# A change to a kernel

A Trainium2 kernel in raw Bass. Each change is traced through the code before it is run; then its result is given, and at the end why.

## The inputs

From the reference program:

~~~python
kernel_name = 'mk_seq_preln_d1_jaxref_r4_a7e169'
~~~

The reference program's inputs, by name, type and shape:

~~~text
L0_attn_x: float32 [4, 512, 512]
L0_attn_w_qkv: float32 [512, 1536]
L0_attn_w_out: float32 [512, 512]
L0_attn_ln_scale: float32 [32]
L0_attn_ln_bias: float32 [32]
L0_ffn_gate_weight: float32 [16, 512]
L0_ffn_expert_bias: float32 [16]
L0_ffn_gate_proj: float32 [16, 256, 512]
L0_ffn_up_proj: float32 [16, 256, 512]
L0_ffn_down_proj: float32 [16, 512, 256]
L0_ffn_shared_gate: float32 [256, 512]
L0_ffn_shared_up: float32 [256, 512]
L0_ffn_shared_down: float32 [512, 256]
~~~

## The kernel

This version passes the check below. Parts that the changes do not touch are left out, as marked.

~~~python
from contextlib import ExitStack
import numpy as np
import concourse.bass as bass
from concourse import mybir
F32 = mybir.dt.float32
F16 = mybir.dt.float16
I32 = mybir.dt.int32
ALU = mybir.AluOpType
ACT = mybir.ActivationFunctionType
AX_X = mybir.AxisListType.X
P = 128
B, N, E = 4, 512, 512
H, D = 16, 32
HG = P // D
NG = H // HG
T = B * N
MB = N // P
EC = E // P
NX, TOPK, NGR, GTOP = 16, 4, 4, 2
GSZ = NX // NGR
FF = 256
FC = FF // P
ROUTE_SCALE = 2.5
EPS = 1e-5
TB = T // P
RT = T * TOPK // P + NX
NT = TB + RT
WC = 32
XW = E + WC
XS, WS = 1024.0, 256.0
HMAX = 4096.0
NC6 = EC + FC
HC = NC6 // 2
PIECE = HC * E // 2
JB = T // P
NCOL = NX * JB
CH = NCOL // P
NEG = 1.0e30
class Tile:
    def __init__(self, r, lo):
        self.r, self.lo, self.par = r, lo, lo % 2
    def at(self, d=0):
        return self.lo + d if self.r is None else self.r * 2 + (self.lo + d)
    def plus(self, d):
        return Tile(self.r, self.lo + d)
    def uses(self, d=0):
        return self.lo // 2 + 1 + d if self.r is None else self.r + (self.lo // 2 + 1 + d)
    def is_(self, n):
        return self.r is None and self.lo == n
    def below(self, n):
        return self.r is None and self.lo < n
    def shared(self):
        return self.lo < TB
def tile_pairs(eng, lo, hi, step):
    with eng.Fori(0, (hi - lo) // 2) as r:
        step(Tile(r, lo))
        step(Tile(r, lo + 1))
def constants():
    c = {}
# ... lines 60 to 71 left out
    c["tie16"] = np.tile((e[None, :] < e[:, None]).reshape(1, NX * NX), (P, 1))
    g = np.arange(NGR)
    c["tie4"] = np.tile((g[None, :] < g[:, None]).reshape(1, NGR * NGR), (P, 1))
    c["iota"] = np.tile(np.arange(NCOL)[None, :], (P, 1))
# ... lines 76 to 82 left out
def build(nc, x, w_qkv, w_out, ln_scale, ln_bias, gate_w, expert_bias, w_experts, cst, out):
    ctx = ExitStack()
    with ctx:
        sb = lambda n, s, d=F32: ctx.enter_context(nc.sbuf_tensor(n, s, d))
        sem = lambda n: ctx.enter_context(nc.semaphore(n))
        x1_dram = nc.dram_tensor("x1_scratch", [TB, P, E], F32, kind="Internal").ap()
        xn_dram = nc.dram_tensor("xn_scratch", [T + P, XW], I32, kind="Internal").ap()
        w16_dram = nc.dram_tensor("w16_scratch", [(NX + 1) * P, 2, NC6, E], F16, kind="Internal").ap()
        EW = EC * 2 * FF
        arena = sb("arena", [P, (NX + 1) * EW])
        EARLY = 5
        SPLIT = 3
# ... lines 95 to 98 left out
        def over(shape):
            n = int(np.prod(shape))
            a = arena[:, top[0]:top[0] + n]
            top[0] += n
            assert top[0] <= (NX + 1) * EW
            return a.rearrange("p (a b) -> p a b", a=shape[0]) if len(shape) == 2 else a
        gu = arena[:].bitcast(F16).rearrange("p (e h c n) -> p e h c n", e=NX + 1, h=2, c=EC)
        wqkv = over([EC, 3 * E])
# ... lines 107 to 112 left out
        C = {k: sb("c_" + k, [P, v.shape[1]]) for k, v in cst.items()}
# ... lines 114 to 122 left out
        seen = sb("seen", [P, MB + 1, NX])
        row_id = sb("row_id", [P, RT], I32)
        expert_id = sb("expert_id", [P, RT], I32)
        oh4 = sb("oh4", [P, MB * TOPK * NX])
        tmp4 = sb("tmp4", [P, MB])
        tile_hot = sb("tile_hot", [P, CH, RT])
        d16, d16i, d2 = sb("d16", [P, 2, NX]), sb("d16i", [P, 2, NX], I32), sb("d2", [P, 3, CH])
        free = sb("free", [P, RT])
        att = ExitStack()
        sa = lambda n, s, d=F32: att.enter_context(nc.sbuf_tensor(n, s, d))
        xin = sa("xin", [P, MB, E])
        vtok = sa("vtok", [P, MB, E])
        qkn = sa("qkn", [P, 2 * E])
        s_p4 = sa("s_p4", [P, 2, HG, N])
        t1, t2 = s_sq[:, 0:2, :].rearrange("p j n -> p (j n)"), s_sq[:, 2:4, :].rearrange("p j n -> p (j n)")
        xn2 = s_p4[:, 0]
        x2T = s_p4[:, 1, 0:2, :].rearrange("p j (c n) -> p j c n", c=EC)
        ra = sa("ra", [P, MB * TOPK, P], F16)
        rb = sa("rb", [P, MB * TOPK, NCOL], F16)
        cmp = rb[:].rearrange("p i n -> p (i n)").bitcast(F32)
        cmp1, cmp2 = cmp[:, 0:MB * NX * NX], cmp[:, MB * NX * NX:2 * MB * NX * NX]
        st = sa("st", [P, MB, 6])
        mv = sa("mv", [P, MB, 2])
        sd = sa("sd", [P, MB])
        hs = sa("hs", [P, 3, 2 * H])
        rec = qkn[:, 0:N]
        xn16 = vtok[:].rearrange("p m e -> p (m e)").bitcast(F16).rearrange("p (m h e) -> p m h e", m=MB, h=2)
        attT = xnT
        sc, bi, mb, rank, ws = (sa(n, [P, MB, NX]) for n in ("sc", "bi", "mb", "rank", "ws"))
        sel = sa("sel", [P, MB, NX])
        gp = sa("gp", [P, 8, MB * NGR * 2])
        ek = sa("ek", [P, MB, TOPK])
        ki = sa("ki", [P, 3, MB * TOPK], I32)
        kf = sa("kf", [P, 2, MB * TOPK])
        tok4 = sa("tok4", [P, MB])
        att.close()
        moe = ExitStack()
        sm = lambda n, s, d=F32: moe.enter_context(nc.sbuf_tensor(n, s, d))
        xg = sm("xg", [P, 2, XW], I32)
        x1r = sm("x1r", [P, 2, E])
        wd = sm("wd", [P, 2, 2, FC, E], F16)
        xgT = sm("xgT", [P, 2, 2 * EC, P], F16)
        sg = sm("sg", [P, 2, FF])
        hh = sm("hh", [P, 2, FF])
        h16 = sm("h16", [P, 2, 2, FF], F16)
        hsc = sm("hsc", [P, 2, 4])
        hT = sm("hT", [P, 2, 2 * FC, P], F16)
        yy = sm("yy", [P, 2, E])
        gidx = sm("gidx", [P, 2], I32)
        sidx = sm("sidx", [P, 1], I32)
        wr = sm("wr", [P, 2])
        moe.close()
        bank = [ctx.enter_context(nc.psum_tensor(f"bank{i}", [P, 512], F32)) for i in range(8)]
        quad = lambda bk: bk[:].rearrange("p (c n) -> p c n", c=4)
        oct16 = lambda bk: bk[:].bitcast(F16).rearrange("p (c n) -> p c n", c=8)
        consts_in, wqkv_in, wout_in, experts_in = map(sem, ("consts_in", "wqkv_in", "wout_in", "experts_in"))
        stage_in = [sem("stage_in0"), sem("stage_in1")]
        halves_out = [sem("halves_out0"), sem("halves_out1")]
        hi_done, lo_done, xhi_done, xn16_ready, up_used = map(sem, (
            "hi_done", "lo_done", "xhi_done", "xn16_ready", "up_used"))
        xin_in, xres_in, x1_out, xn2_out = map(sem, ("xin_in", "xres_in", "x1_out", "xn2_out"))
        memset_done = sem("memset_done")
        var1, std1, xn_ready = sem("var1"), sem("std1"), sem("xn_ready")
        xT_ps, xT_sb, qkv_ps = sem("xT_ps"), sem("xT_sb"), sem("qkv_ps")
        rope_parts, rotated, mean_ready, centred, squares, hvar, hstd, hrstd, qkn_ready = map(sem, (
            "rope_parts", "rotated", "mean_ready", "centred", "squares", "hvar", "hstd", "hrstd", "qkn_ready"))
        v_sb, qkT_ps, qkT_sb = sem("v_sb"), sem("qkT_ps"), sem("qkT_sb")
        scores_ps, sq_done, p4_done, p4_masked, pv_done, att_done = map(sem, (
            "scores_ps", "sq_done", "p4_done", "p4_masked", "pv_done", "att_done"))
        proj_ps, x1_ready, var2, std2, xn2_ready = map(sem, ("proj_ps", "x1_ready", "var2", "std2", "xn2_ready"))
        x2T_ps, x2T_sb, logits_ps, scores_sig, sel_ready, pos_ps, ab_ready, tab_ps = map(sem, (
            "x2T_ps", "x2T_sb", "logits_ps", "scores_sig", "sel_ready", "pos_ps", "ab_ready", "tab_ps"))
        count_ps, tiles_known, ids_ps, ids_ready = map(sem, (
            "count_ps", "tiles_known", "ids_ps", "ids_ready"))
        weights_ready, weights_out, zeros_out, weights_here = map(sem, (
            "weights_ready", "weights_out", "zeros_out", "weights_here"))
        chain = sem("chain")
        xg_in = [sem("xg_in0"), sem("xg_in1")]
        rows_in = [sem("rows_in0"), sem("rows_in1")]
        wd_in = [sem("wd_in0"), sem("wd_in1")]
        added = sem("added")
        gT_ps, gT_sb, gu_ps, silu_done, h_ready, hT_ps, hT_sb, y_ps, y_sb = map(sem, (
            "gT_ps", "gT_sb", "gu_ps", "silu_done", "h_ready", "hT_ps", "hT_sb", "y_ps", "y_sb"))
        x1r_in = [sem("x1r_in0"), sem("x1r_in1")]
        fin_out = [sem("fin_out0"), sem("fin_out1")]
        NCST = len(cst) + 6
        block = ctx.enter_context(nc.Block())
        FIRST = 9
        def all_tiles(eng, step, routing):
            for t in range(FIRST):
                step(Tile(None, t))
                routing(t)
            tile_pairs(eng, FIRST, TB - 1, step)
            for t in range(TB - 1, TB + 3):
                step(Tile(None, t))
            tile_pairs(eng, TB + 3, NT - 1, step)
            step(Tile(None, NT - 1))
        @block.sync
        def _(sp):
            sp.dma_start(xin[:], x[0]).then_inc(xin_in, 16)
            for k, v in cst.items():
                sp.dma_start(C[k][:], v).then_inc(consts_in, 16)
            for j in range(HG):
                if j < 2:
                    sp.dma_start(ln_s[64 * j:64 * j + 64, :], ln_scale[64 * j:64 * j + 64, :]).then_inc(consts_in, 16)
                else:
                    sp.dma_start(ln_b[64 * j - 128:64 * j - 64, :], ln_bias[64 * j - 128:64 * j - 64, :]).then_inc(consts_in, 16)
            sp.dma_start(gwT[:], gate_w).then_inc(consts_in, 16)
            sp.dma_start(ebias[:], expert_bias).then_inc(consts_in, 16)
            sp.dma_start(wqkv, w_qkv).then_inc(wqkv_in, 16)
            sp.dma_start(xres[:], x[0]).then_inc(xres_in, 16)
            sp.dma_start(wout, w_out).then_inc(wout_in, 16)
            sp.wait_ge(memset_done, 1)
            zeros = s_p4[:, 0, 0:2, :].rearrange("p j n -> p (j n)")
            sp.dma_start(xn_dram[T:T + P, :], zeros[:, 0:XW].bitcast(I32)).then_inc(weights_out, 16)
            sp.dma_start(out[T:T + P, :], zeros[:, 0:E]).then_inc(zeros_out, 16)
            def load_half(n):
                if n >= 2:
                    sp.wait_ge(lo_done, 2 * (n - 1))
                e, j = divmod(n, 2)
                sp.dma_start(stage[:, j], w_experts[e][:, j]).then_inc(stage_in[j], 16)
            def store_half(n):
                sp.wait_ge(lo_done, 2 * (n + 1))
                e, j = divmod(n, 2)
                sp.dma_start(w16_dram[e * P:e * P + P, :, HC * j:HC * j + HC, :].rearrange("p h c n -> p h (c n)"),
                             halves[:, j]).then_inc(halves_out[j], 16)
            def load_expert(e):
                sp.dma_start(gu[:, bass.ds(e, 1)].rearrange("p a h c n -> p (a h) (c n)"),
                             w16_dram[bass.ds(e * P, P), :, 0:EC, :].rearrange("p h c n -> p h (c n)")
                             ).then_inc(experts_in, 16)
            def store_weights(b):
                sp.wait_ge(weights_ready, b + 1)
                sp.dma_start(xn_dram[N * b:N * b + N, E:XW].rearrange("(m p) e -> p m e", p=P),
                             wrow[:].bitcast(I32)).then_inc(weights_out, 16)
            NH = 2 * (NX + 1)
            load_half(0)
            load_half(1)
            for b in range(B):
# ... lines 261 to 275 left out
                sp.dma_start(xn_dram[N * b:N * b + N, 0:E].rearrange("(m p) e -> p m e", p=P),
                             xn16.rearrange("p m h e -> p m (h e)").bitcast(I32)).then_inc(xn2_out, 16)
                if b + 1 < B:
                    sp.wait_ge(x1_out, 16 * (b + 1))
                    sp.dma_start(xres[:], x[b + 1]).then_inc(xres_in, 16)
            def load_rows(t):
                k = t.par
                if not t.below(2):
                    sp.wait_ge(gT_ps, t.at(-1))
                sp.dma_start(xg[:, k, 0:E], xn_dram[bass.ds(t.at() * P, P), 0:E]).then_inc(rows_in[k], 16)
            def load_residual(t):
                sp.dma_start(x1r[:, t.par], x1_dram[bass.ds(t.at(), 1)].rearrange("m p e -> p (m e)")
                             ).then_inc(x1r_in[t.par], 16)
            def store_result(t):
                sp.wait_ge(y_sb, t.at(1))
                sp.dma_start(out[bass.ds(t.at() * P, P), :], yy[:, t.par]).then_inc(fin_out[t.par], 16)
            def load_down(t):
                k = t.par
                if not t.below(2):
                    sp.wait_ge(y_ps, t.at(-1))
                e = 0 if t.shared() else sp.value_load(expert_id[0:1, bass.ds(t.at(-TB), 1)], min_val=0, max_val=NX)
                sp.dma_start(wd[:, k].rearrange("p h c n -> p h (c n)"),
                             w16_dram[bass.ds(e * P, P), :, EC:NC6, :].rearrange("p h c n -> p h (c n)")
                             ).then_inc(wd_in[k], 16)
            def shared_step(t):
                if not t.is_(TB - 2):
                    load_rows(t.plus(2))
                if not t.is_(0):
                    store_result(t.plus(-1))
                    load_residual(t.plus(1))
            def shared_and_expert(t):
                shared_step(t)
                load_expert(t.at(EARLY - 1))
# ... lines 309 to 311 left out
            for t in range(2):
                load_rows(Tile(None, t))
                load_down(Tile(None, t))
                load_residual(Tile(None, t))
            for n in range(NH - 2, NH):
                store_half(n)
            shared_step(Tile(None, 0))
            for j in range(2):
                sp.wait_ge(halves_out[j], 16 * (NX + 1))
            LATE = NX + 1 - EARLY
            tile_pairs(sp, 1, 1 + LATE, shared_and_expert)
            store_weights(B - 1)
            for t in range(1 + LATE, TB - 1):
                shared_step(Tile(None, t))
            sp.wait_ge(ids_ready, 1)
            load_down(Tile(None, TB))
            for t in range(TB - 2, TB):
                store_result(Tile(None, t))
            load_down(Tile(None, TB + 1))
            tile_pairs(sp, TB + 2, NT, load_down)
        @block.tensor
        def _(pe):
            pe.wait_ge(consts_in, 16 * NCST)
            pe.wait_ge(memset_done, 1)
            def transposed_rows(b, src, ready, m, done, copied):
                pe.wait_ge(ready, b * MB + (m + 1))
                if m >= 2:
                    pe.wait_ge(copied, b * MB + (m - 1))
                for c in range(EC):
                    mm = pe.transpose(quad(bank[4 + m % 2])[:, c], src[:, m, c * P:c * P + P], ident)
                mm.then_inc(done, 1)
            def qkv(b, m):
                pe.wait_ge(xT_sb, b * MB + (m + 1))
                for w in range(3):
                    if m:
                        pe.wait_ge(*((rope_parts, b * MB + m) if w < 2 else (v_sb, b * MB + m)))
                    for c in range(EC):
                        mm = pe.matmul(bank[w][:], xnT[:, c, m * P:m * P + P], wqkv[:, c, w * E:w * E + E],
                                       start=(c == 0), stop=(c == EC - 1))
                    mm.then_inc(qkv_ps, 1)
            def qk_transposes(b, m):
                pe.wait_ge(qkn_ready, b * MB + (m + 1))
                if m:
                    pe.wait_ge(qkT_sb, b * (2 * MB) + 2 * m)
                for w in range(2):
                    for g in range(NG):
                        mm = pe.transpose(quad(bank[6 + w])[:, g], qkn[:, w * E + g * P:w * E + g * P + P], ident)
                    mm.then_inc(qkT_ps, 1)
            def logits(b, m):
                pe.wait_ge(x2T_sb, b * MB + (m + 1))
                for c in range(EC):
                    mm = pe.matmul(bank[3][:, m * NX:m * NX + NX], x2T[:, m % 2, c, :], gwT[:, c, :],
                                   start=(c == 0), stop=(c == EC - 1))
                if m == MB - 1:
                    mm.then_inc(logits_ps, 1)
            def places(b, bk=bank[4]):
                pe.wait_ge(sel_ready, b + 1)
                for m in range(MB):
                    o = bk[:, m * NX:m * NX + NX]
                    pe.matmul(o, C["before"][:], sel[:, m, :], start=True, stop=False)
                    mm = pe.matmul(o, ones[:], seen[:, m, :], start=False, stop=True)
                mm.then_inc(pos_ps, 1)
            def table(b, bk=bank[5]):
                pe.wait_ge(ab_ready, b + 1)
                for h in range(CH):
                    for i in range(MB * TOPK):
                        mm = pe.matmul(bk[:, h * P:h * P + P], rb[:, i, h * P:h * P + P], ra[:, i, :],
                                       start=(i == 0), stop=(i == MB * TOPK - 1))
                mm.then_inc(tab_ps, 1)
            def sequence(b, before):
# ... lines 382 to 403 left out
                for i in range(NG * MB + 1):
                    if i == 0 and before is not None:
                        pe.wait_ge(scores_sig, b)
                    if i < NG * MB:
                        g, kb = divmod(i, MB)
                        for j in range(HG):
# ... lines 410 to 412 left out
                            pe.matmul(bank[j][:, 0:N - P * kb], kT[r, g, P * kb:P * kb + P], qT[r, g, P * kb:N],
                                      start=True, stop=True).then_inc(scores_ps, 1)
                    if i:
                        g, kb = divmod(i - 1, MB)
                        if kb == 0 and g:
                            pe.wait_ge(att_done, b * NG + g)
                        for j in range(HG):
# ... lines 420 to 422 left out
                            pe.matmul(bank[6][r, P * kb:N], vtok[:, kb, (g * HG + j) * D:(g * HG + j) * D + D], p4,
                                      start=(kb == 0), stop=(kb == MB - 1), skip_group_check=True)
                            mm = pe.matmul(bank[7][r, P * kb:N], ones[:, 0:D], p4,
                                           start=(kb == 0), stop=(kb == MB - 1), skip_group_check=True)
                        mm.then_inc(pv_done, 1)
                    if before is not None:
# ... lines 429 to 447 left out
            def gather_T(t):
                k = t.par
                if t.shared():
                    pe.wait_ge(rows_in[k], t.uses() * 16)
                else:
                    pe.wait_ge(xg_in[k], t.plus(-TB).uses() * 16)
                if not t.below(2):
                    pe.wait_ge(gT_sb, t.at(-1))
                for c in range(2 * EC):
                    mm = pe.transpose(oct16(bank[k])[:, c], xg[:, k, 0:E].bitcast(F16)[:, c * P:c * P + P], ident16[:])
                mm.then_inc(gT_ps, 1)
            def gate_up(t, e, chunks):
                k = t.par
                for c in chunks:
                    for xh, wh in ((0, 0), (0, 1), (1, 0)):
                        w = gu[:, 0, wh, c, :] if e is None else gu[:, bass.ds(e, 1), wh, c, :]
                        mm = pe.matmul(bank[2 + k][:], xgT[:, k, xh * EC + c, :], w,
                                       start=(c == 0 and xh + wh == 0), stop=(c == EC - 1 and xh == 1))
                return mm
            def hidden_T(t):
                k = t.par
                pe.wait_ge(h_ready, t.at(1))
                if not t.below(1):
                    pe.wait_ge(hT_sb, t.at())
                for c in range(2 * FC):
                    mm = pe.transpose(oct16(bank[4])[:, c], h16[:, k, c // FC, (c % FC) * P:(c % FC) * P + P], ident16[:])
                mm.then_inc(hT_ps, 1)
            def down(t):
                k = t.par
                pe.wait_ge(hT_sb, t.at(1))
                pe.wait_ge(wd_in[k], 16 if t.shared() else t.plus(-TB).uses(1) * 16)
                if not t.below(2):
                    pe.wait_ge(y_sb, t.at(-1))
                for c in range(FC):
                    for hh_, wh in ((0, 0), (0, 1), (1, 0)):
                        mm = pe.matmul(bank[5 + k][:], hT[:, k, hh_ * FC + c, :], wd[:, k, wh, c, :],
                                       start=(c == 0 and hh_ + wh == 0), stop=(c == FC - 1 and hh_ == 1))
                mm.then_inc(y_ps, 1)
            def step(t):
                e = None if t.shared() else pe.value_load(expert_id[0:1, bass.ds(t.at(-TB), 1)], min_val=0, max_val=NX)
                if t.is_(TB):
                    pe.wait_ge(experts_in, 16 * (NX + 1))
                if not t.is_(NT - 1):
                    gather_T(t.plus(1))
                pe.wait_ge(gT_sb, t.at(1))
                if not t.below(2):
                    pe.wait_ge(h_ready, t.at(-1))
                gate_up(t, e, range(EC - 1))
                if not t.is_(0):
                    hidden_T(t.plus(-1))
                gate_up(t, e, range(EC - 1, EC)).then_inc(gu_ps, 1)
                if not t.is_(0):
                    down(t.plus(-1))
            def routing(t):
                if t == 2:
# ... lines 503 to 505 left out
                elif t == 6:
                    pe.wait_ge(sel_ready, B + 1)
                    pe.matmul(bank[7][:, 0:NX], ones[:], seen[:, 0, :], start=True, stop=True).then_inc(count_ps, 1)
                elif t == 7:
                    pe.wait_ge(tiles_known, 1)
                    for h in range(CH):
                        pe.matmul(bank[7][:, 0:RT], slot_tab[:, h, :], tile_hot[:, h, :], start=(h == 0), stop=(h == CH - 1))
                    for h in range(CH):
                        mm = pe.matmul(bank[7][:, RT:2 * RT], C["col_id"][:, h * P:h * P + P], tile_hot[:, h, :],
                                       start=(h == 0), stop=(h == CH - 1))
                    mm.then_inc(ids_ps, 1)
                    pe.wait_ge(ids_ready, 1)
            pe.wait_ge(experts_in, 16 * EARLY)
            gather_T(Tile(None, 0))
            all_tiles(pe, step, routing)
            hidden_T(Tile(None, NT - 1))
            down(Tile(None, NT - 1))
        @block.scalar
        def _(act):
            act.wait_ge(consts_in, 16 * NCST)
            act.wait_ge(memset_done, 1)
            def split_hi(j, q):
                a = slice(q * PIECE, q * PIECE + PIECE)
                act.activation(halves[:, j, 0, a], stage[:, j, a], ACT.Copy, scale=WS).then_inc(hi_done, 1)
            def split_next(b, i):
                j, q = i // 2 % 2, i % 2
                if q == 0:
                    act.wait_ge(stage_in[j], b * (16 * MB) + 16 * (i // 4 + 1))
                    if i >= 4 or not isinstance(b, int):
                        act.wait_ge(halves_out[j], b * (16 * MB) + 16 * (i // 4))
                split_hi(j, q)
            def copy_rows(b, m):
                act.wait_ge(x2T_ps, b * MB + (m + 1))
                act.activation(x2T[:, m % 2], quad(bank[4 + m % 2]), ACT.Copy).then_inc(x2T_sb, 1)
            def gate_scores(b):
                act.wait_ge(logits_ps, b + 1)
                act.activation(sc[:].rearrange("p m e -> p (m e)"), bank[3][:, 0:MB * NX], ACT.Sigmoid).then_inc(scores_sig, 1)
            def qkT(b, m):
                for w, dst in enumerate((qT, kT)):
                    act.wait_ge(qkT_ps, b * (2 * MB) + (2 * m + w + 1))
                    act.activation(dst[:, :, m * P:m * P + P], quad(bank[6 + w]), ACT.Identity,
                                   bias=ln_b[:, 0:1], scale=ln_s[:, 0:1]).then_inc(qkT_sb, 1)
            def deviation(n):
                act.wait_ge(var1, n)
                act.activation(sd[:], mv[:, :, 1], ACT.Sqrt, bias=eps[:, 0:1]).then_inc(std1, 1)
# ... lines 551 to 595 left out
            def copy_hidden(t):
                k = t.par
                act.wait_ge(hT_ps, t.at(1))
                if not t.below(2):
                    act.wait_ge(y_ps, t.at(-1))
                act.activation(hT[:, k], oct16(bank[4])[:, 0:2 * FC], ACT.Copy).then_inc(hT_sb, 1)
            def copy_T(t):
                k = t.par
                act.wait_ge(gT_ps, t.at(1))
                if not t.below(2):
                    act.wait_ge(gu_ps, t.at(-1))
                act.activation(xgT[:, k], oct16(bank[k]), ACT.Copy).then_inc(gT_sb, 1)
            def step(t):
                k = t.par
                if not t.is_(NT - 1):
                    copy_T(t.plus(1))
                if not t.is_(0):
                    copy_hidden(t.plus(-1))
                act.wait_ge(gu_ps, t.at(1))
                if not t.below(2):
                    act.wait_ge(up_used, t.at(-1))
                act.activation(sg[:, k], bank[2 + k][:, 0:FF], ACT.Silu, scale=1.0 / (XS * WS)).then_inc(silu_done, 1)
            copy_T(Tile(None, 0))
            all_tiles(act, step, lambda t: None)
            copy_hidden(Tile(None, NT - 1))
        @block.gpsimd
        def _(pool):
            pool.memset(ones[:], 1.0)
            pool.memset(seen[:, 0, :], 0.0)
            pool.memset(slot_tab[:], 0.0)
            pool.memset(wrow[:], 0.0)
            pool.memset(s_p4[:, 0, 0:2, :], 0.0)
            pool.memset(eps[:], EPS)
            pool.drain()
            pool.memset(tile_hot[:], 0.0).then_inc(memset_done, 1)
            pool.wait_ge(consts_in, 16 * NCST)
            heads = lambda a: a.rearrange("p (h d) -> p h d", d=D)
            per_head = lambda a: a.unsqueeze(2).to_broadcast([P, 2 * H, D])
            def sequence(b):
                for m in range(MB):
                    pool.wait_ge(rope_parts, b * MB + (m + 1))
                    pool.tensor_tensor(t1[:], t1[:], t2[:], ALU.add).then_inc(rotated, 1)
                    pool.wait_ge(mean_ready, b * MB + (m + 1))
                    pool.tensor_tensor(heads(t1), heads(t1), per_head(hs[:, 0, :]), ALU.subtract).then_inc(centred, 1)
                    pool.wait_ge(hrstd, b * MB + (m + 1))
                    if m:
                        pool.wait_ge(qkT_ps, b * (2 * MB) + 2 * m)
                    pool.tensor_tensor(heads(qkn[:]), heads(t1), per_head(hs[:, 2, :]), ALU.mult).then_inc(qkn_ready, 1)
                for n in range(NG * MB * HG):
                    pool.wait_ge(p4_done, b * (NG * MB * HG) + (n + 1))
                    d = s_p4[:, (n // HG) % 2, n % HG, 0:P]
                    pool.tensor_tensor(d, d, C["causal"][:], ALU.mult).then_inc(p4_masked, 1)
            sequence(0)
            with pool.Fori(0, B - 1) as r:
                sequence(r + 1)
            def weight(t):
                k = t.par
                pool.wait_ge(gT_ps, t.at(1))
                pool.wait_ge(h_ready, t.at(-1))
                e = pool.value_load(expert_id[0:1, bass.ds(t.at(-TB), 1)], min_val=0, max_val=NX)
                pool.tensor_copy(wr[:, k:k + 1], xg[:, k, E:XW].bitcast(F32)[:, bass.ds(e, 1)]
                                 ).then_inc(weights_here, 1)
            def gather(t):
                k = t.par
                pool.wait_ge(gT_ps, t.at(-1))
                pool.tensor_copy(gidx[:, k:k + 1], row_id[:, bass.ds(t.at(-TB), 1)])
                pool.drain()
                pool.indirect_dma_start(out=xg[:, k], out_offset=None, in_=xn_dram,
                                        in_offset=bass.IndirectOffsetOnAxis(ap=gidx[:, k:k + 1], axis=0)
                                        ).then_inc(xg_in[k], 16)
            def scatter(t):
                pool.wait_ge(y_sb, t.at(1))
                if not t.is_(TB):
                    pool.wait_ge(added, t.at(-TB) * 16)
                pool.tensor_copy(sidx[:], row_id[:, bass.ds(t.at(-TB), 1)])
                pool.drain()
                pool.indirect_dma_start(out=out, out_offset=bass.IndirectOffsetOnAxis(ap=sidx[:], axis=0),
                                        in_=yy[:, t.par], in_offset=None, compute_op=ALU.add).then_inc(added, 16)
            def step(t):
                weight(t.plus(-2))
                gather(t)
                scatter(t.plus(-4))
            pool.wait_ge(ids_ready, 1)
            pool.wait_ge(xn2_out, 16 * B)
            pool.wait_ge(weights_out, 16 * (B + 1))
            for t in range(TB, TB + 4):
                if t >= TB + 2:
                    weight(Tile(None, t - 2))
                gather(Tile(None, t))
            for k in range(2):
                pool.wait_ge(fin_out[k], 16 * TB // 2)
            pool.wait_ge(zeros_out, 16)
            for t in range(TB + 4, TB + 6):
                step(Tile(None, t))
            tile_pairs(pool, TB + 6, NT, step)
            for t in range(NT, NT + 2):
                weight(Tile(None, t - 2))
                scatter(Tile(None, t - 4))
            for t in range(NT, NT + 2):
                scatter(Tile(None, t - 2))
            pool.wait_ge(added, 16 * RT)
        @block.vector
        def _(dve):
            dve.wait_ge(consts_in, 16 * NCST)
            dve.wait_ge(memset_done, 1)
            heads = lambda a: a.rearrange("p (h d) -> p h d", d=D)
            def norm_stats(m, src, last):
                dve.bn_stats(st[:, m, :], src[:, m, :])
                if last is not None:
                    dve.drain()
                    for k in range(MB):
                        i = dve.bn_aggr(mv[:, k, :], st[:, k, :])
                    i.then_inc(last, 1)
            def normed(dst, src, ready):
                dve.reciprocal(sd[:], sd[:])
                dve.drain()
                for m in range(MB):
                    dve.tensor_scalar(dst[:, m, :], src[:, m, :], mv[:, m, 0:1], sd[:, m:m + 1],
                                      ALU.subtract, ALU.mult).then_inc(ready, 1)
            def split_lo(j, q):
                a = slice(q * PIECE, q * PIECE + PIECE)
                dve.scalar_tensor_tensor(out=halves[:, j, 1, a], in0=stage[:, j, a], scalar=WS, in1=halves[:, j, 0, a],
                                         op0=ALU.mult, op1=ALU.subtract).then_inc(lo_done, 1)
            dve.tensor_copy(ident16[:], C["ident16"][:]).then_inc(chain, 1)
            fl = lambda a: a.rearrange("p m e -> p (m e)")
            n1, n2 = MB * NGR, MB * NGR * 2
            oh = oh4[:].rearrange("p (m k e) -> p m k e", m=MB, k=TOPK)
            row = lambda a: a.unsqueeze(2).to_broadcast([P, MB, TOPK, NX])
            member = lambda a: a.unsqueeze(2).to_broadcast([P, n1, GSZ])
            groups = lambda a: fl(a).rearrange("p (g s) -> p g s", s=GSZ)
            def compare(val, n):
                q = "p (m e f) -> p m e f"
                c1 = cmp1[:, 0:MB * n * n].rearrange(q, m=MB, e=n)
                c2 = cmp2[:, 0:MB * n * n].rearrange(q, m=MB, e=n)
                f = val.unsqueeze(2).to_broadcast([P, MB, n, n])
                e = val.unsqueeze(3).to_broadcast([P, MB, n, n])
                dve.tensor_tensor(c1, f, e, ALU.is_gt)
                dve.tensor_tensor(c2, f, e, ALU.is_equal)
                dve.drain()
            def ranks(dst, n, tie):
                q = "p (m e f) -> p m e f"
                c1 = cmp1[:, 0:MB * n * n].rearrange(q, m=MB, e=n)
                c2 = cmp2[:, 0:MB * n * n].rearrange(q, m=MB, e=n)
                dve.tensor_tensor(c2, c2, tie.rearrange("p (e f) -> p e f", e=n).unsqueeze(1).to_broadcast(
                    [P, MB, n, n]), ALU.mult)
                dve.drain()
                dve.tensor_tensor(c1, c1, c2, ALU.add)
                dve.drain()
                dve.tensor_reduce(dst, c1, AX_X, ALU.add)
                dve.drain()
            def group_sums(b):
                dve.tensor_copy(tok4[:], C["token"][:, bass.ds(b * MB, MB)])
                dve.wait_ge(scores_sig, b + 1)
                dve.tensor_tensor(bi[:], sc[:], ebias[:].unsqueeze(1).to_broadcast([P, MB, NX]), ALU.add)
                dve.drain()
                pr = fl(bi[:]).rearrange("p (g two) -> p g two", two=2)
# ... lines 752 to 761 left out
                dve.drain()
                dve.tensor_tensor(gp[:, 6, 0:n1], gp[:, 2, 0:n1], gp[:, 5, 0:n1], ALU.add)
                dve.drain()
            def group_choice():
                gs = gp[:, 6, 0:n1].rearrange("p (m g) -> p m g", m=MB)
                compare(gs, NGR)
                ranks(gp[:, 7, 0:n1].rearrange("p (m g) -> p m g", m=MB), NGR, C["tie4"][:])
                dve.tensor_scalar(gp[:, 5, 0:n1], gp[:, 7, 0:n1], float(GTOP), None, ALU.is_lt)
                dve.drain()
                dve.tensor_scalar(gp[:, 4, 0:n1], gp[:, 5, 0:n1], NEG, -NEG, ALU.mult, ALU.add)
                dve.tensor_tensor(groups(mb[:]), groups(bi[:]), member(gp[:, 5, 0:n1]), ALU.mult)
                dve.drain()
                dve.tensor_tensor(groups(mb[:]), groups(mb[:]), member(gp[:, 4, 0:n1]), ALU.add)
                dve.drain()
            def expert_choice():
                ranks(rank[:], NX, C["tie16"][:])
                dve.tensor_scalar(sel[:], rank[:], float(TOPK), None, ALU.is_lt)
                dve.drain()
                for m in range(MB):
                    i = dve.tensor_tensor(seen[:, m + 1, :], seen[:, m, :], sel[:, m, :], ALU.add)
                    if m == MB - 1:
                        i.then_inc(sel_ready, 1)
                    dve.drain()
            def choice_weights(b):
                dve.tensor_tensor(ws[:], sc[:], sel[:], ALU.mult)
                dve.drain()
                dve.tensor_reduce(tmp4[:, 0:MB], ws[:], AX_X, ALU.add)
                dve.drain()
                dve.tensor_scalar(tmp4[:, 0:MB], tmp4[:, 0:MB], 1e-20, None, ALU.add)
                dve.drain()
                dve.reciprocal(tmp4[:, 0:MB], tmp4[:, 0:MB])
# ... lines 793 to 801 left out
            def chosen(dst, val):
                c1 = cmp1[:, 0:MB * TOPK * NX].rearrange("p (m k e) -> p m k e", m=MB, k=TOPK)
                dve.tensor_tensor(c1, oh, val, ALU.mult)
                dve.drain()
                dve.tensor_reduce(dst, c1, AX_X, ALU.add)
                dve.drain()
            def choice_values():
                chosen(ek[:], C["iota"][:, 0:NX].unsqueeze(1).unsqueeze(1).to_broadcast([P, MB, TOPK, NX]))
            def choice_places(b, bk=bank[4]):
# ... lines 811 to 822 left out
                dve.scalar_tensor_tensor(out=kf[:, 1, :], in0=ek[:].rearrange("p m k -> p (m k)"), scalar=float(JB),
                                         in1=kf[:, 1, :], op0=ALU.mult, op1=ALU.add)
                dve.drain()
            def place_rows(m):
                for i in range(m * TOPK, m * TOPK + TOPK):
                    dve.tensor_scalar(ra[:, i, :], C["iota"][:, 0:P], kf[:, 0, i:i + 1], None, ALU.is_equal)
                    k = dve.tensor_scalar(rb[:, i, :], C["iota"][:], kf[:, 1, i:i + 1], tok4[:, i // TOPK:i // TOPK + 1],
                                          ALU.is_equal, ALU.mult)
                if m == MB - 1:
                    k.then_inc(ab_ready, 1)
            def add_table(b, bk=bank[5]):
                dve.wait_ge(tab_ps, b + 1)
                dve.tensor_tensor(slot_tab[:].rearrange("p h r -> p (h r)"), slot_tab[:].rearrange("p h r -> p (h r)"),
                                  bk[:, 0:NCOL], ALU.add)
            def first_norm_stats(n):
                dve.wait_ge(xin_in, n * 16)
                for m in range(MB):
                    norm_stats(m, xin, var1 if m == MB - 1 else None)
            def first_norm(n):
                dve.wait_ge(std1, n)
                normed(xin, xin, xn_ready)
            def finish(b, g):
                dve.wait_ge(pv_done, b * (NG * MB) + (g * MB + MB))
                dve.reciprocal(rec, bank[7][:])
                dve.drain()
                dve.tensor_tensor(attT[:, g, :], bank[6][:], rec, ALU.mult).then_inc(att_done, 1)
            def sequence(b, before):
                for m in range(MB):
# ... lines 851 to 862 left out
                    dve.wait_ge(rotated, b * MB + (m + 1))
                    dve.tensor_reduce(hs[:, 0, :], heads(t1), AX_X, ALU.add)
                    dve.drain()
                    dve.tensor_scalar(hs[:, 0, :], hs[:, 0, :], 1.0 / D, None, ALU.mult).then_inc(mean_ready, 1)
                    dve.wait_ge(squares, b * MB + (m + 1))
                    dve.tensor_reduce(hs[:, 0, :], heads(t2), AX_X, ALU.add).then_inc(hvar, 1)
                    dve.wait_ge(hstd, b * MB + (m + 1))
                    dve.reciprocal(hs[:, 2, :], hs[:, 1, :]).then_inc(hrstd, 1)
# ... lines 871 to 907 left out
                for m in range(MB):
                    dve.wait_ge(proj_ps, b * MB + (m + 1))
                    dve.tensor_tensor(xres[:, m, :], xres[:, m, :], bank[m][:], ALU.add).then_inc(x1_ready, 1)
                dve.drain()
                for m in range(MB):
                    norm_stats(m, xres, var2 if m == MB - 1 else None)
                dve.wait_ge(std2, b + 1)
                normed(xn2, xres, xn2_ready)
# ... lines 916 to 932 left out
            def find_tiles():
                dve.wait_ge(count_ps, 1)
                nt, base = d16[:, 0, :], d16[:, 1, :]
                dve.tensor_scalar(nt, bank[7][:, 0:NX], float(P - 1), None, ALU.add)
                dve.drain()
                dve.tensor_copy(d16i[:, 0, :], nt)
# ... lines 939 to 946 left out
                dve.drain()
                dve.tensor_reduce(base, big.rearrange("p (e f) -> p e f", e=NX), AX_X, ALU.add)
                dve.drain()
                hot = C["col_onehot"][:].rearrange("p (h e) -> p h e", h=CH)
                for i, v in enumerate((base, nt)):
                    o = oh4[:, i * CH * NX:(i + 1) * CH * NX].rearrange("p (h e) -> p h e", h=CH)
                    dve.tensor_tensor(o, hot, v.unsqueeze(1).to_broadcast([P, CH, NX]), ALU.mult)
                    dve.drain()
                    dve.tensor_reduce(d2[:, i, :], o, AX_X, ALU.add)
                dve.drain()
                dve.tensor_tensor(d2[:, 2, :], C["col_piece"][:], d2[:, 1, :], ALU.is_lt)
                dve.tensor_tensor(d2[:, 0, :], d2[:, 0, :], C["col_piece"][:], ALU.add)
                dve.drain()
                dve.scalar_tensor_tensor(out=d2[:, 0, :], in0=d2[:, 0, :], scalar=1.0, in1=d2[:, 2, :], op0=ALU.add, op1=ALU.mult)
                dve.drain()
                dve.tensor_scalar(d2[:, 0, :], d2[:, 0, :], -1.0, None, ALU.add)
                dve.drain()
                for h in range(CH):
                    k = dve.tensor_scalar(tile_hot[:, h, :], C["iota"][:, 0:RT], d2[:, 0, h:h + 1], None, ALU.is_equal)
                k.then_inc(tiles_known, 1)
            def find_rows():
                dve.wait_ge(ids_ps, 1)
                dve.tensor_scalar(free[:], bank[7][:, 0:RT], 0.0, C["free_row"][:, 0:1], ALU.is_equal, ALU.mult)
                dve.drain()
                dve.scalar_tensor_tensor(out=free[:], in0=bank[7][:, 0:RT], scalar=-1.0, in1=free[:],
                                         op0=ALU.add, op1=ALU.add)
                dve.tensor_copy(expert_id[:], bank[7][:, RT:2 * RT])
                dve.drain()
                dve.tensor_copy(row_id[:], free[:]).then_inc(ids_ready, 1)
            def routing(t):
                b = B - 1
# ... lines 978 to 996 left out
            def hidden(t):
                k = t.par
                h, mx = hh[:, k], hsc[:, k, 0:1]
                dve.wait_ge(silu_done, t.at(1))
                dve.tensor_tensor(h, sg[:, k], bank[2 + k][:, FF:2 * FF], ALU.mult).then_inc(up_used, 1)
                dve.drain()
                dve.tensor_reduce(mx, h, AX_X, ALU.max, apply_absolute_value=True)
                dve.drain()
                dve.tensor_scalar(hsc[:, k, 1:2], mx, 1e-30, 1.0 / HMAX, ALU.max, ALU.mult)
# ... lines 1006 to 1008 left out
                if t.shared():
                    dve.tensor_scalar(hsc[:, k, 3:4], hsc[:, k, 1:2], back, None, ALU.mult)
                else:
                    dve.wait_ge(weights_here, t.at(1 - TB))
                    dve.tensor_scalar(hsc[:, k, 3:4], hsc[:, k, 1:2], back, wr[:, k:k + 1], ALU.mult, ALU.mult)
                dve.drain()
                if not t.below(2):
                    dve.wait_ge(hT_ps, t.at(-1))
                dve.tensor_scalar(h16[:, k, 0], h, hsc[:, k, 2:3], None, ALU.mult)
# ... lines 1018 to 1020 left out
            def output(t):
                k = t.par
                if t.shared():
                    dve.wait_ge(x1r_in[k], t.uses() * 16)
                    if not t.below(2):
                        dve.wait_ge(fin_out[k], t.uses(-1) * 16)
                    dve.wait_ge(y_ps, t.at(1))
                    dve.scalar_tensor_tensor(out=yy[:, k], in0=bank[5 + k][:], scalar=hsc[:, k, 3:4], in1=x1r[:, k],
                                             op0=ALU.mult, op1=ALU.add).then_inc(y_sb, 1)
                    return
                if t.below(TB + 2):
                    dve.wait_ge(fin_out[k], 16 * TB // 2)
                else:
                    dve.wait_ge(added, t.at(-TB - 1) * 16)
                dve.wait_ge(y_ps, t.at(1))
                dve.tensor_scalar(yy[:, k], bank[5 + k][:], hsc[:, k, 3:4], None, ALU.mult).then_inc(y_sb, 1)
            def step(t):
                hidden(t)
                if not t.is_(0):
                    output(t.plus(-1))
            all_tiles(dve, step, routing)
            output(Tile(None, NT - 1))
def kernel(**inputs):
    import concourse.bacc as bacc
# ... lines 1045 to 1053 left out
    arrays = {
# ... lines 1055 to 1057 left out
        "ln_scale": put(np.tile(a["attn_ln_scale"], HG)[:, None]),
        "ln_bias": put(np.tile(a["attn_ln_bias"], HG)[:, None]),
        "gate_w": put(a["ffn_gate_weight"].T.reshape(EC, P, NX).transpose(1, 0, 2)),
        "expert_bias": put(np.tile(a["ffn_expert_bias"][None, :], (P, 1))),
        "w_experts": put(chunks.reshape(NX + 1, P, 2, HC * E)),
    }
    consts = constants()
    nc = bacc.Bacc("TRN2", target_bir_lowering=False, num_devices=1)
    dram = lambda n, v: nc.dram_tensor(n, v.shape, F32, kind="ExternalInput").ap()
    aps = {k: dram(k, v) for k, v in arrays.items()}
    cst = {k: dram("const_" + k, v) for k, v in consts.items()}
    out = nc.dram_tensor("out", (T + P, E), F32, kind="ExternalOutput").ap()
# ... lines 1070 to 1074 left out
~~~

## The check

Each version is built for the chip and then run in the instruction-level simulator with its race detector on. The run must end, and the outputs must be finite and agree with the reference within bounds. A version can fail by a data race, a semaphore race, a deadlock, NaN or inf, wrong values, a read of memory that it has not written, or a refusal by the build. The simulator fills memory that was never written with NaN and refuses most reads of bytes that still belong to an earlier tile.

## Change 1, to the kernel above

~~~diff
--- before.py
+++ after.py
@@ -169,7 +169,7 @@
         hT = sm("hT", [P, 2, 2 * FC, P], F16)
         yy = sm("yy", [P, 2, E])
         gidx = sm("gidx", [P, 2], I32)
-        sidx = sm("sidx", [P, 1], I32)
+        sidx = sm("sidx", [P, 2], I32)
         wr = sm("wr", [P, 2])
         moe.close()
         bank = [ctx.enter_context(nc.psum_tensor(f"bank{i}", [P, 512], F32)) for i in range(8)]
@@ -196,6 +196,7 @@
             "count_ps", "tiles_known", "ids_ps", "ids_ready"))
         weights_ready, weights_out, zeros_out, weights_here = map(sem, (
             "weights_ready", "weights_out", "zeros_out", "weights_here"))
+        numbers = sem("numbers")
         chain = sem("chain")
         xg_in = [sem("xg_in0"), sem("xg_in1")]
         rows_in = [sem("rows_in0"), sem("rows_in1")]
@@ -655,44 +656,75 @@
                 e = pool.value_load(expert_id[0:1, bass.ds(t.at(-TB), 1)], min_val=0, max_val=NX)
                 pool.tensor_copy(wr[:, k:k + 1], xg[:, k, E:XW].bitcast(F32)[:, bass.ds(e, 1)]
                                  ).then_inc(weights_here, 1)
+            def gather_numbers(t, again=False):
+                if not t.below(TB + 2):
+                    pool.wait_ge(xg_in[t.par], t.plus(-TB).uses(0 if again else -1) * 16)
+                pool.tensor_copy(gidx[:, t.par:t.par + 1], row_id[:, bass.ds(t.at(-TB), 1)]).then_inc(numbers, 1)
+            def scatter_numbers(t):
+                pool.tensor_copy(sidx[:, t.par:t.par + 1], row_id[:, bass.ds(t.at(-TB), 1)]).then_inc(numbers, 1)
             def gather(t):
                 k = t.par
-                pool.wait_ge(gT_ps, t.at(-1))
-                pool.tensor_copy(gidx[:, k:k + 1], row_id[:, bass.ds(t.at(-TB), 1)])
-                pool.drain()
                 pool.indirect_dma_start(out=xg[:, k], out_offset=None, in_=xn_dram,
                                         in_offset=bass.IndirectOffsetOnAxis(ap=gidx[:, k:k + 1], axis=0)
                                         ).then_inc(xg_in[k], 16)
             def scatter(t):
-                pool.wait_ge(y_sb, t.at(1))
-                if not t.is_(TB):
-                    pool.wait_ge(added, t.at(-TB) * 16)
-                pool.tensor_copy(sidx[:], row_id[:, bass.ds(t.at(-TB), 1)])
-                pool.drain()
-                pool.indirect_dma_start(out=out, out_offset=bass.IndirectOffsetOnAxis(ap=sidx[:], axis=0),
-                                        in_=yy[:, t.par], in_offset=None, compute_op=ALU.add).then_inc(added, 16)
+                k = t.par
+                pool.indirect_dma_start(out=out, out_offset=bass.IndirectOffsetOnAxis(ap=sidx[:, k:k + 1], axis=0),
+                                        in_=yy[:, k], in_offset=None, compute_op=ALU.add).then_inc(added, 16)
+            def weight_and_rows(t):
+                weight(t.plus(-2))
+                pool.wait_ge(weights_here, t.at(-1 - TB))
+                pool.wait_ge(numbers, t.at(-1 - TB) * 2 if not t.below(TB + 4) else t.at(2 - TB))
+                if t.is_(NT - 1):
+                    gather_numbers(t.plus(-1), again=True)
+                else:
+                    gather_numbers(t.plus(1))
+                gather(t)
             def step(t):
-                weight(t.plus(-2))
-                gather(t)
+                weight_and_rows(t)
+                pool.wait_ge(y_sb, t.at(-3))
+                pool.wait_ge(added, t.at(-4 - TB) * 16)
+                scatter_numbers(t.plus(-3))
                 scatter(t.plus(-4))
             pool.wait_ge(ids_ready, 1)
+            gather_numbers(Tile(None, TB))
             pool.wait_ge(xn2_out, 16 * B)
             pool.wait_ge(weights_out, 16 * (B + 1))
-            for t in range(TB, TB + 4):
-                if t >= TB + 2:
-                    weight(Tile(None, t - 2))
-                gather(Tile(None, t))
+            pool.wait_ge(gT_ps, TB - 1)
+            pool.wait_ge(numbers, 1)
+            gather_numbers(Tile(None, TB + 1))
+            gather(Tile(None, TB))
+            pool.wait_ge(gT_ps, TB)
+            pool.wait_ge(numbers, 2)
+            scatter_numbers(Tile(None, TB))
+            gather(Tile(None, TB + 1))
+            gather_numbers(Tile(None, TB + 2))
+            for t in range(TB + 2, TB + 4):
+                weight_and_rows(Tile(None, t))
             for k in range(2):
                 pool.wait_ge(fin_out[k], 16 * TB // 2)
             pool.wait_ge(zeros_out, 16)
-            for t in range(TB + 4, TB + 6):
-                step(Tile(None, t))
-            tile_pairs(pool, TB + 6, NT, step)
-            for t in range(NT, NT + 2):
-                weight(Tile(None, t - 2))
-                scatter(Tile(None, t - 4))
-            for t in range(NT, NT + 2):
-                scatter(Tile(None, t - 2))
+            t = Tile(None, TB + 4)
+            weight_and_rows(t)
+            pool.wait_ge(y_sb, t.at(-3))
+            scatter_numbers(t.plus(-3))
+            scatter(t.plus(-4))
+            step(Tile(None, TB + 5))
+            tile_pairs(pool, TB + 6, NT - 2, step)
+            step(Tile(None, NT - 2))
+            step(Tile(None, NT - 1))
+            for t in range(NT, NT + 4):
+                t = Tile(None, t)
+                if t.below(NT + 2):
+                    weight(t.plus(-2))
+                pool.wait_ge(y_sb, t.at(-3))
+                pool.wait_ge(added, t.at(-4 - TB) * 16)
+                pool.wait_ge(numbers, RT + t.at(-2 - TB))
+                if t.below(NT + 3):
+                    scatter_numbers(t.plus(-3))
+                else:
+                    gather_numbers(t.plus(-4), again=True)
+                scatter(t.plus(-4))
             pool.wait_ge(added, 16 * RT)
         @block.vector
         def _(dve):
~~~

### Trace

1. Hunks. Constants: TB = 2048/128 = 16, RT = 64+16 = 80, NT = 96.
- - Hunk 1: `sidx` grows from [P,1] to [P,2] I32.
- Hunk 2: new semaphore `numbers`.
- Hunk 3: `gather_numbers` and `scatter_numbers` copy `row_id` into `gidx[:, par]` and `sidx[:, par]` and increment `numbers`. Both `pool.drain()` calls go. `gather` loses `wait_ge(gT_ps, t.at(-1))`. `scatter` loses its `y_sb` and `added` waits, which move to the callers.
- Same hunk: new `weight_and_rows` and `step`, new prologue for tiles 16 to 20, loop 22..93, tail 94..99.

2. Order of increments of `numbers` (G = gather_numbers, S = scatter_numbers). Prologue: G16=1, G17=2, S16=3, G18=4. `weight_and_rows(18)`: G19=5. (19): G20=6. Tile 20: G21=7, S17=8. Tile 21: G22=9, S18=10. For 20 ≤ t ≤ 94: G(t+1) = 2(t−20)+7, S(t−3) = 2(t−20)+8. Tile 94: 155, 156. Tile 95: G94 again=157, S92=158. Tail: S93=159, S94=160, S95=161, G95 again=162.

3. Is `gidx` written before each gather reads it? `gather(16)` follows `wait_ge(numbers, 1)` (G16), `gather(17)` follows `wait_ge(numbers, 2)` (G17). In `weight_and_rows`, t=18 waits t+2−16 = 4 (G18) and t=19 waits 5 (G19). t=20 is static and not below 20, so it waits (20−17)·2 = 6 = G20. t=21 waits 8, and G21=7. t=22 waits 10, G22=9. t=95 waits 156, G95=155. Each value equals the number of copies issued up to that point, except t=18, 19 where it is also the full count (4, 5). All increments come from Pool copies, and the wait demands every one issued, so completion order among them does not matter.

4. The prologue waits: at `wait_ge(numbers, 1)` only G16 is issued, at `wait_ge(numbers, 2)` only G16 and G17. No later increment can stand in for the intended one.

5. Is `sidx` written before each scatter? `scatter(t−4)` needs S(t−4), issued in step t−1 with count 2(t−21)+8 = 2t−34. The wait in step t is 2(t−17) = 2t−34, exactly that copy. `scatter(16)` at tile 20 needs S16=3 and the wait was 6. Tail: RT + t − 18 gives 158 at t=96 (S92), 159 at 97 (S93), 160 at 98 (S94), 161 at 99 (S95). Every scatter finds its indices complete.

6. Can G(t+1) overwrite `gidx` while gather(t−1), same slot, still reads it? It waits `xg_in[par]` ≥ `plus(-TB).uses(-1)*16`. For G18: lo=2, uses(−1) = 1+1−1 = 1, so 16 = gather(16) done. G19: lo=3, 16 on slot 1 = gather(17). In the loop with lo=22, r=0: G23 has lo=7, r+3+1−1 = 3, 48 = gathers 17, 19, 21. Second half: G24 has lo=8, 4, 64 = gathers 16 to 22. G95: lo=79, 39, gathers 17..93 number 39. `again` G94: lo=78, uses(0) = 40 = gathers 16..94, issued in step 94. `again` G95 at t=99: 40 = gathers 17..95. G16 and G17 are first writes of their slots. The DMA's completion covers its index read.

7. Can S(t−3) overwrite `sidx` under scatter(t−5)? Scatter(n) is number n−15, so scatter(t−5) is number t−20; `wait_ge(added, t.at(-4 - TB) * 16)` waits (t−20)·16, exactly it. t=21: 16 = scatter(16), then S18 writes slot 0. Tile 20 has no `added` wait, but S17 is the first write of slot 1. The scatter issued next, t−4, uses the other slot. The same wait keeps one scatter in flight at a time, which the Trainium skill (DMA: Bandwidth & Descriptors) requires of accumulating DMAs on the same bytes. 80 scatters run (16 at tile 20, 17..91 in steps 21..95, 92..95 in the tail), so `16 * RT` is reached.

8. `y_sb`: old `t.at(1)` for tile n is n+1; the new `t.at(-3)` for n = t−4 gives t−3, the same. `fin_out` and `zeros_out` waits still precede scatter(16). The DVE's `added` wait in `output` counts scatters whose order is unchanged.

9. Removed `gT_ps` wait in `gather`: gather(t) overwrites `xg[:, k]`, last transposed for tile t−2, needing `gT_ps` ≥ t−1. `weight(t-2)` waits `gT_ps, t.at(1)` = t−1 just before. For tiles 16 and 17 explicit waits 15 and 16 stand in the prologue. Those also imply that `load_rows` 14 and 15 landed, since PE waited on `rows_in` before transposing.

10. Removed drain: `weight(t-2)` reads `xg[:, k, E:XW]` and gather(t) overwrites it. The old drain ordered these. The new `wait_ge(weights_here, t.at(-1 - TB))` = t−17: weight(n) is increment n−15, so weight(t−2) is t−17. t=18 gives 1, t=95 gives 78; the wait names the copy just issued, and no later one exists yet. The tail's weight(94), weight(95) have no gather behind them, and the total of 80 meets DVE's `t.at(1 - TB)` for t=95.

11. Neighbouring Pool copies. The Trainium skill (GPSIMD Engine Reference) warns that consecutive Pool instructions are no barrier between cores. G, S and `weight` copies write `gidx`, `sidx`, `wr`, distinct tensors, and read only `row_id` and `xg`. `row_id` is written before `ids_ready`, which precedes G16. Rewrites of one slot are separated by the `numbers` wait and the DMA wait. The operands are the earlier I32 SBUF copies with a column offset of 4 bytes, element-aligned.

12. Does the early S16 or G16 hit attention tiles aliasing the `moe` space? Both come after `ids_ready`, raised by DVE in `routing` among the shared tiles, after all its sequences. G16 is now ahead of the `xn2_out` wait, and SP's store reads `xn16` inside `vtok`. `vtok` occupies bytes 8192 to 16384 per partition of the scope. `gidx` lies after xg 4352 + x1r 4096 + wd 8192 + xgT 4096 + sg 2048 + hh 2048 + h16 2048 + hsc 32 + hT 2048 + yy 4096 ≈ 33 KB, inside `s_p4` (20480 to 36864), not `vtok`. The zero stores read `s_p4[:, 0, 0:2]`, 20480 to 24576, also clear of it. The lines ordering those stores against later use are left out.

13. Deadlock? New blocking waits: G18 in the prologue waits for gather(16), already issued; G(t+1) waits for gather(t−1), issued a step earlier. `numbers` and `weights_here` depend on Pool's own issued copies. Other waits keep their order relative to gathers. Loop bounds 22..94 give 36 pairs, and `is_(NT - 1)` acts only on the static tile 95. In the loop `t.at(...) * 2` is a register expression of the kind `t.at(-TB) * 16` forms; peak 162.

14. No fault was found. The riskiest new access is gather(t) overwriting `xg` without a drain, closed by `pool.wait_ge(weights_here, t.at(-1 - TB))`; next is the `sidx` rewrite, closed by the `added` wait. The version should pass.

Verdict before the run: it passes the check (chance of passing: 82 in 100).

### Result

The version passed the check.

## Why change 1 passed

A near version failed with a data race:

~~~text
RaceCondition: Single-core race (core 0)
WRITE(xg) without proper synchronization with prior op READ(xg) which is Pool instruction #323, but this WRITE is only synchronized with Pool instructions through #322. The current op is SDMA packets on SWDGE queue 0 (qPoolDynamic) engines 0,1,2,3,4,5,6,7,8,9,10,11,12,13,14,15 (#2 on engine 0).
Prior Instruction I-4339 :  PL TensorCopy out=[dt.float32@wr_set:[[2, 128], [1, 1]]] in=[dt.float32@xg_set:R[Pool_tmp_4344][[1088, 128], [1, 1]]]  update:S[weights_here]++1
[cut]
~~~

From that version to this one (the hunks that bear on the fault; 2 others are left out):

~~~diff
--- before.py
+++ after.py
@@ -672,10 +672,15 @@
                 pool.indirect_dma_start(out=out, out_offset=bass.IndirectOffsetOnAxis(ap=sidx[:, k:k + 1], axis=0),
                                         in_=yy[:, k], in_offset=None, compute_op=ALU.add).then_inc(added, 16)
+            def weight_and_rows(t):
+                weight(t.plus(-2))
+                pool.wait_ge(weights_here, t.at(-1 - TB))
+                pool.wait_ge(numbers, t.at(-1 - TB) * 2 if not t.below(TB + 4) else t.at(2 - TB))
+                if t.is_(NT - 1):
+                    gather_numbers(t.plus(-1), again=True)
+                else:
+                    gather_numbers(t.plus(1))
+                gather(t)
             def step(t):
-                pool.wait_ge(numbers, t.at(-TB - 1) * 2)
-                weight(t.plus(-2))
-                gather(t)
-                if not t.is_(NT - 1):
-                    gather_numbers(t.plus(1))
+                weight_and_rows(t)
                 pool.wait_ge(y_sb, t.at(-3))
                 pool.wait_ge(added, t.at(-4 - TB) * 16)
@@ -694,18 +699,12 @@
             scatter_numbers(Tile(None, TB))
             gather(Tile(None, TB + 1))
+            gather_numbers(Tile(None, TB + 2))
             for t in range(TB + 2, TB + 4):
-                gather_numbers(Tile(None, t))
-                pool.wait_ge(numbers, t - TB + 2)
-                weight(Tile(None, t - 2))
-                gather(Tile(None, t))
-            gather_numbers(Tile(None, TB + 4))
+                weight_and_rows(Tile(None, t))
             for k in range(2):
                 pool.wait_ge(fin_out[k], 16 * TB // 2)
             pool.wait_ge(zeros_out, 16)
             t = Tile(None, TB + 4)
-            pool.wait_ge(numbers, 6)
-            weight(t.plus(-2))
-            gather(t)
-            gather_numbers(t.plus(1))
+            weight_and_rows(t)
             pool.wait_ge(y_sb, t.at(-3))
             scatter_numbers(t.plus(-3))
~~~

The weak place is slot `xg[:, k]`: `weight(t-2)` reads one of its columns `E:XW`, then `gather(t)` overwrites the slot. In the original kernel the `pool.drain()` inside `gather` separated the two. This change removes it, and `pool.wait_ge(weights_here, t.at(-1 - TB))` takes its place. weight(n) is increment n−15, so t−17 names the copy just issued: 1 at t=18, 78 at t=95.

The near version ran `weight(...)` then `gather(...)` with nothing between, and its `numbers` wait stood before the weight copy. The message names that copy, I-4339: a Pool TensorCopy from `xg` to `wr` that updates `weights_here`, with row step 1088 = 2·544. The DMA write was synchronised only through #322, while the read is #323. The pair is likely weight(16) and gather(18), with #322 likely the tile-18 index copy covered by `numbers` ≥ 4.

The deciding rule fits the message and the original kernel: a DMA issued from Pool is not ordered after an earlier Pool compute instruction unless a wait or a drain covers it. The Trainium skill (GPSIMD Engine Reference) agrees: completion gates whatever waits on an instruction's semaphore and does not hold back the next Pool instruction. Whether the unguarded gather corrupts `wr` on a chip: not run.

The trace in hindsight. Step 10 decided it, and the near version's race shows that this wait carries the load. The counts in steps 2, 3, 5, 6 and 7 recount as written (156 at t=95, 158 to 161 in the tail, 80 scatters), as does the 33056-byte offset behind step 12.

Step 12 rested on a guess that both scopes start at the same address in declaration order, and on left-out `routing` and `sequence` lines. Step 13 assumed that the builder accepts `t.at(...) * 2`. The pass settles the second, and shows that the simulator's detector raised nothing on the first.

To carry over. When a `drain()` before a Pool-issued DMA is replaced by semaphores, list every earlier Pool instruction that the drain covered, including reads of the DMA's destination and not only the index copy. Check that each one that conflicts with the DMA (reads what it writes, or writes what it reads or writes) is covered by a completion wait of the right count before the DMA.
